# A change to a kernel

A Trainium2 kernel in raw Bass. Each change is traced through the code before it is run; then its result is given, and at the end why.

## The inputs

The reference program's inputs, by name, type and shape:

~~~text
L0_attn_x: float32 [8, 256, 128]
L0_attn_ln_g: float32 [128]
L0_attn_ln_b: float32 [128]
L0_attn_w1_w: float32 [128, 128]
L0_attn_w1_b: float32 [128]
L0_attn_v1_w: float32 [128, 128]
L0_attn_v1_b: float32 [128]
L0_attn_w2_w: float32 [128, 128]
L0_attn_w2_b: float32 [128]
L0_attn_conv_w: float32 [128, 1, 3]
L0_attn_A_log: float32 [128, 16]
L0_attn_D_skip: float32 [128]
L0_attn_W_dt: float32 [128, 128]
L0_attn_b_dt: float32 [128]
L0_attn_W_B: float32 [128, 16]
L0_attn_W_C: float32 [128, 16]
L0_ffn_Wqkv: float32 [6, 128, 3072]
L0_ffn_q_scale: float32 [6, 64]
L0_ffn_k_scale: float32 [6, 64]
L0_ffn_Wo: float32 [6, 1024, 128]
L0_ffn_ln_g: float32 [6, 128]
L0_ffn_ln_b: float32 [6, 128]
L0_ffn_W1: float32 [6, 128, 682]
L0_ffn_b1: float32 [6, 682]
L0_ffn_W2: float32 [6, 341, 128]
L0_ffn_b2: float32 [6, 128]
~~~

## The kernel

This version passes the check below. Parts that the changes do not touch are left out, as marked.

~~~python
from contextlib import ExitStack
import numpy as np
import concourse.bass as bass
from concourse import mybir
F32 = mybir.dt.float32
BF16 = mybir.dt.bfloat16
F32R = mybir.dt.float32r
ALU = mybir.AluOpType
ACT = mybir.ActivationFunctionType
AX = mybir.AxisListType
P = 128
BATCH, SEQ = 8, 256
HEADS, DH = 16, 64
PAIRS = HEADS // 2
WIN = 32
NWIN = SEQ // WIN
CHUNK_SEQS = 2
COLS = CHUNK_SEQS * SEQ
CHUNKS = BATCH // CHUNK_SEQS
TOKENS = BATCH * SEQ
DEPTH = 6
INNER = HEADS * DH
HIDDEN = int(P * 4 * 2 / 3)
HIDDEN_CUTS = [(a, min(P, HIDDEN - a)) for a in range(0, HIDDEN, P)]
STATES = 16
QK_SCALE = 8.0
EPS = 1e-5
SUBSTEPS = PAIRS
RING = 12
SCORES_LAG = SUBSTEPS + 2
PROBS_LAG = SCORES_LAG + 1
VALUES_LAG = SCORES_LAG + 2
V_LAG = 5
GROUPS = HEADS // 4
ITEM_WINS = CHUNK_SEQS * NWIN
NORM_ROWS = 2 * GROUPS
C_IDENT, C_CENTER, C_MEAN, C_SUMSEL = 0, P, 2 * P, 2 * P + 1
C_TABLES = C_SUMSEL + 64
C_STAY = C_TABLES + 4 * SEQ
C_MASK = C_STAY
C_SPREAD = C_MASK + NWIN * 2 * WIN
C_END = C_SPREAD + GROUPS * P
HEAD_ORDER = [32 * f + 16 * q + r for q in range(2) for f in range(2) for r in range(16)]
PARTNER = [(i + 16) % 32 for i in range(32)]
V_QS, V_QSR, V_KS, V_KSR, V_G, V_B, V_B2, V_BA, V_BG, V_END = 0, 1, 2, 3, 4, 5, 6, 7, 10, 13
M_G, M_B, M_W1B, M_V1B, M_W2B, M_D, M_BDT, M_CONV, M_ALOG, M_END = 0, 1, 2, 3, 4, 5, 6, 7, 10, 26
def norm_row(p, which):
    return 32 * (2 * (p % 2) + which) + 2 * (p // 2)
class Signal:
    def __init__(self, sem):
        self.sem, self.count = sem, 0
    def next(self, by=1):
        self.count += by
        return (self.sem, self.count)
class Queue:
    def __init__(self):
        self.ops, self.seen = [], {}
    def __call__(self, make, after=(), signal=None, by=1):
        for event in after:
# ... lines 60 to 62 left out
            if self.seen.get(sem, 0) < value:
                self.seen[sem] = value
                self.ops.append(lambda e, s=sem, v=value: e.wait_ge(s, v))
        if make is None:
            return None
# ... lines 68 to 70 left out
        event = signal.next(by)
        self.ops.append(lambda e: make(e).then_inc(signal.sem, by))
        return event
    def run(self, e):
        for op in self.ops:
            op(e)
def macaron_kernel(nc, x_in, consts_in, vec_in, mvec_in, wqkv_in, wo_in, w1_in, w2_in,
                   mw_in, wb_in, out):
    ctx = ExitStack()
    with ctx:
        def sb(name, shape, dt=F32):
            return ctx.enter_context(nc.sbuf_tensor(name, shape, dt))
        def bank(name):
            return ctx.enter_context(nc.psum_tensor(name, [P, COLS], F32))
        def sig(name):
            return Signal(ctx.enter_context(nc.semaphore(name)))
        consts = sb("consts", [P, C_STAY])
        ident = consts[:, C_IDENT:C_IDENT + P]
# ... lines 89 to 98 left out
        wqk_hi = sb("wqk_hi", [P, PAIRS, 2 * P], F32R)
        wqk_lo = sb("wqk_lo", [P, PAIRS, 2 * P], F32R)
# ... lines 101 to 107 left out
        qk_ring = [sb("q_ring", [P, RING, COLS]), sb("k_ring", [P, RING, COLS])]
        v_buf = sb("v_buf", [P, 2, 2 * NWIN, 4 * DH])
# ... lines 110 to 125 left out
        base_dram = nc.dram_tensor("base_dram", [P, TOKENS], F32).ap()
        proj = [bank("proj_q"), bank("proj_k")]
        scores = bank("scores")
        attp = [bank("attp0"), bank("attp1")]
        sums = bank("sums")
# ... lines 131 to 133 left out
        def S(name):
            if name not in by_name:
                by_name[name] = sig(name)
            return by_name[name]
        def barrier():
            for q in (pe, dve, act, pool, sp):
                q(None, [(s.sem, s.count) for s in by_name.values() if s.count])
        gen_state = {"n": 0, "read": [None, None]}
        def take_bank():
            i = gen_state["n"] % 2
            gen_state["n"] += 1
            return i, general[i], gen_state["read"][i]
        def bank_read(i, event):
            gen_state["read"][i] = event
        ev_const = sp(lambda e: e.dma_start(consts[:, :], consts_in[:, 0:C_STAY]), signal=S("consts_loaded"), by=16)
# ... lines 149 to 161 left out
        ev = None
# ... lines 163 to 172 left out
        last = {"centered_read": None, "rstd_read": None, "var_t_read": None}
        def norm_center(src, ready):
            i, g, free = take_bank()
            ev = pe(lambda e: e.matmul(g[:, :], center, src, start=True, stop=True),
                    [free, ready], signal=S("ln_centered"))
            ev = dve(lambda e: e.tensor_copy(centered[:, :], g[:, :]),
                     [ev, last["centered_read"]], signal=S("ln_center_kept"))
            bank_read(i, ev)
            return pool(lambda e: e.tensor_tensor(rstd[:, :], centered[:, :], centered[:, :], ALU.mult),
                        [ev, last["rstd_read"]], signal=S("ln_squared"))
        def norm_var(squared):
            i, g, free = take_bank()
            ev = pe(lambda e: e.matmul(g[:, :], mean, rstd[:, :], start=True, stop=True),
                    [free, squared], signal=S("ln_var"))
            ev = dve(lambda e: e.tensor_scalar(rstd[:, :], g[:, :], EPS, None, ALU.add),
                     [ev], signal=S("ln_var_kept"))
            bank_read(i, ev)
            ev = dve(lambda e: e.transpose(var_t.rearrange("p w k -> p (w k)"), rstd[:, :]),
                     [ev, last["var_t_read"]], signal=S("ln_var_turned"))
            return dve(lambda e: e.reciprocal(var_t[:, :, 0:1], var_t[:, :, 0:1]), [ev], signal=S("ln_inv"))
        def norm_root(inv):
            ev = act(lambda e: e.activation(var_t[:, :, 0:1], var_t[:, :, 0:1], ACT.Sqrt), [inv],
                     signal=S("ln_rstd"))
            ev = dve(lambda e: e.transpose(rstd[:, :], var_t[:, :, 0:1].broadcast_to([P, ITEM_WINS, WIN])),
                     [ev], signal=S("ln_rstd_turned"))
            last["var_t_read"] = ev
            return ev
        def norm_apply(ev, dst, gain=None, bias=None, dst_free=()):
            to = dst if gain is None else centered[:, :]
            ev = pool(lambda e: e.tensor_tensor(to, centered[:, :], rstd[:, :], ALU.mult),
                      [ev, *dst_free], signal=S("ln_scaled"))
            last["rstd_read"] = last["centered_read"] = ev
            if gain is not None:
                ev = pool(lambda e: e.tensor_scalar(dst, centered[:, :], gain, bias, ALU.mult, ALU.add),
                          [ev], signal=S("ln_affine"))
                last["centered_read"] = ev
            return ev
        xs_read = [None] * CHUNKS
        def shift_tokens(c, ready, x_wait=None):
            src = x[:, c * COLS:(c + 1) * COLS].rearrange("p (s t) -> p s t", s=CHUNK_SEQS)
            dst = xs[:, c * CHUNK_SEQS:(c + 1) * CHUNK_SEQS, :]
            act(lambda e: e.activation(dst[0:64, :, :], src[0:64, :, :], ACT.Copy),
                [ready, xs_read[c], ev_zero])
            return act(lambda e: e.activation(dst[64:P, :, 1:SEQ], src[64:P, :, 0:SEQ - 1], ACT.Copy),
                       signal=S("shifted_tokens"))
# ... lines 218 to 230 left out
        def stack(xs_ready):
# ... lines 232 to 245 left out
            def load_tables(layer):
                for which in range(2):
                    w_ready["sin", layer, which] = pool(
                        lambda e, which=which: e.tensor_scalar(sin_scaled[:, which, :], tables[:, 2 * which + 1, :],
                        vcol(layer, V_QSR + 2 * which), None, ALU.mult),
                        [slot_free["sin"][which], ev_vec, ev_const], signal=S("sin_scaled"))
            def load_v(layer):
                i = vround["n"] % 2
                vround["n"] += 1
                w_ready["wv", layer] = (i, sp(lambda e: e.dma_start(wv[:, i, :], wqkv_in[layer][:, 2 * INNER:]),
                                              [slot_free["wv"][i]], signal=S(f"wv{i}_loaded"), by=16))
            def load_wo(layer):
                src = wo_in[layer].rearrange("(p d) n -> d p n", d=P)
                w_ready["wo", layer] = sp(lambda e: e.dma_start(wo[:, :, :], src), [slot_free["wo"]],
                                          signal=S("wo_loaded"), by=16)
            def load_w1(layer):
                w_ready["w1", layer] = sp(lambda e: e.dma_start(w1[:, :], w1_in[layer]), [slot_free["w1"]],
                                          signal=S("w1_loaded"), by=16)
            def load_w2(layer):
                full = len(HIDDEN_CUTS) - 1
                src = w2_in[layer][0:full * P, :].rearrange("(j d) n -> d j n", d=P)
                sp(lambda e: e.dma_start(w2[:, 0:full, :], src), [slot_free["w2"]],
                   signal=S("w2_loaded"), by=16)
                a, n = HIDDEN_CUTS[-1]
                w_ready["w2", layer] = sp(lambda e: e.dma_start(w2[0:n, full, :], w2_in[layer][a:a + n, :]),
                                          signal=S("w2_loaded"), by=16)
            def vcol(layer, i):
                return vec[:, layer * V_END + i:layer * V_END + i + 1]
            def split_tokens(n):
                c, r = items[n][1], n % 2
                src = xs[:, c * CHUNK_SEQS:(c + 1) * CHUNK_SEQS, :].rearrange("p s t -> p (s t)")
                ev = act(lambda e: e.activation(xs_hi[:, r, :], src, ACT.Copy), [x_state[c], misc["xs_parts"][r]],
                         signal=S("xs_hi_made"))
                state[n]["xs"] = dve(lambda e: e.tensor_tensor(xs_lo[:, r, :], src, xs_hi[:, r, :].bitcast(F32),
                                     ALU.subtract), [ev], signal=S("xs_lo_made"))
# ... lines 281 to 294 left out
                def by_seq(a):
                    return a.rearrange("p (s t) -> p s t", s=CHUNK_SEQS)
                def both(a):
                    return a.unsqueeze(1).broadcast_to([P, CHUNK_SEQS, SEQ])
# ... lines 299 to 313 left out
            def sum_squares(n, couple):
                for j in range(4):
                    p, which = 2 * couple + j // 2, j % 2
                    sel = consts[:, C_SUMSEL + 30 - 2 * couple:C_SUMSEL + 62 - 2 * couple]
                    wait = [state[n]["sq", p, which]]
                    if couple == 0:
                        wait += [misc["sums_read"], ev_const]
                    ev = pe(lambda e, j=j, sel=sel: e.matmul(sums[32 * j:32 * j + 32, :], sel,
                            squares[:, j, :], start=(couple == 0), stop=(couple == PAIRS // 2 - 1)),
                            wait, signal=S("squares_summed") if j == 3 else None)
                misc["squares"] = [ev] * 4
                state[n]["sums"] = ev
            def invert_norms(n):
                ev = dve(lambda e: e.tensor_scalar(inv_norm[:, :], sums[:, :], 1e-24, None, ALU.max),
                         [state[n]["sums"], misc["inv_read"]], signal=S("sums_kept"))
                misc["sums_read"] = ev
                ev = dve(lambda e: e.transpose(norm_t.rearrange("p w h -> p (w h)"), inv_norm[:, :]),
                         [ev, misc["norm_t_read"]], signal=S("sums_turned"))
                used = norm_t[:, :, 0:NORM_ROWS]
                ev = dve(lambda e: e.reciprocal(used, used), [ev], signal=S("sums_inverted"))
                state[n]["inverted"] = ev
# ... lines 335 to 346 left out
            def turn_k_norms(n):
                ev = dve(lambda e: e.transpose(inv_norm[:, :], norm_t.rearrange("p w h -> p (w h)")),
                         [state[n]["k_root"]], signal=S("k_norms_turned"))
                misc["norm_t_read"] = state[n]["k_turned"] = ev
            def split_k_norms(n):
                ev = state[n]["k_turned"]
                ev = act(lambda e: e.activation(inv_hi[:, :], inv_norm[:, :], ACT.Copy),
                                         [ev, misc["inv_parts_read"]], signal=S("inv_hi_made"))
                state[n]["inv"] = misc["inv_read"] = dve(
                    lambda e: e.tensor_tensor(inv_lo[:, :], inv_norm[:, :], inv_hi[:, :].bitcast(F32), ALU.subtract),
                    [ev], signal=S("inv_lo_made"))
# ... lines 358 to 410 left out
            def spread_keys(y):
                return y.unsqueeze(2).broadcast_to([P, NWIN, 2 * WIN])
# ... lines 413 to 436 left out
            def attend_exp(n, s):
                y = probs[:, s % 2, :]
                state[n]["exp", s] = act(lambda e: e.activation(y, y, ACT.Exp), [state[n]["scaled", s]],
                                         signal=S("exponent"))
            def attend_probs(n, s):
                b = s % 2
                def cube(y):
                    return y.rearrange("p (w k) -> p w k", w=NWIN)
                ev = dve(lambda e: e.tensor_reduce(row_sum[:, b, :], cube(probs[:, b, :]), AX.X, ALU.add),
                         [state[n]["exp", s]], signal=S("row_sum"))
                ev = dve(lambda e: e.reciprocal(row_sum[:, b, :], row_sum[:, b, :]), [ev], signal=S("row_inv"))
                state[n]["p", s] = pool(lambda e: e.tensor_tensor(cube(probs[:, b, :]), cube(probs[:, b, :]),
                                        spread_keys(row_sum[:, b, :]), ALU.mult), [ev], signal=S("probs_done"))
            def attend_turn(n, s):
                b = s % 2
                ev = dve(lambda e: e.transpose(probs_t[:, b, :], probs[:, b, :]),
                         [state[n]["p", s], misc["probs_t_read"][b]], signal=S("probs_turned"))
                misc["probs_read"][b] = ev
                state[n]["pt", s] = ev
            def attend_values(n, s, blocks, done):
                group, seq = s // CHUNK_SEQS, s % CHUNK_SEQS
                b = s % 2
                for kb in blocks:
                    width = 2 * WIN if kb < NWIN - 1 else WIN
                    for h in range(4):
# ... lines 462 to 465 left out
                        ev = pe(lambda e, o=o, lhs=lhs, rhs=rhs, kb=kb: e.matmul(o, lhs, rhs, start=(kb == 0),
                                stop=True, skip_group_check=True),
                                [state[n]["pt", s], state[n]["v", (seq + 1) * NWIN // 2 - 1], *misc["attp"]],
                                signal=S("valued") if end else None)
                if not done:
                    return
                misc["probs_t_read"][b] = ev
                v_read[n % 2] = ev
                for j in range(2):
                    to = att[:, 2 * group + j, seq * SEQ:(seq + 1) * SEQ]
                    k = act(lambda e, j=j, to=to: e.activation(to, attp[j][:, 0:SEQ], ACT.Copy),
                            [ev, att_read[2 * group + j]], signal=S("att_kept"))
                    misc["attp"][j] = k
                state[n]["att"] = k
            def project_out(n, pairs):
                layer, c = items[n]
                i, g, free = take_bank()
                for p in pairs:
                    ev = pe(lambda e, p=p: e.matmul(g[:, :], wo[:, p, :], att[:, p, :], start=(p == pairs[0]),
                                                    stop=(p == pairs[-1])),
                            [free, w_ready["wo", layer], state[n]["att"]],
                            signal=S("out_projected") if p == pairs[-1] else None)
                for p in pairs:
                    att_read[p] = ev
                slot_free["wo"] = ev
                xc = x[:, c * COLS:(c + 1) * COLS]
                ev = dve(lambda e: e.tensor_tensor(xc, xc, g[:, :], ALU.add), [ev, x_state[c]],
                         signal=S("att_added"))
                bank_read(i, ev)
                if pairs[-1] < PAIRS - 1:
                    x_state[c] = ev
                    return
                x_state[c] = shift_tokens(c, ev)
                if c == CHUNKS - 1 and layer + 1 < DEPTH:
                    load_wo(layer + 1)
            def ffn_center(n):
                c = items[n][1]
                rhs = xs[:, c * CHUNK_SEQS:(c + 1) * CHUNK_SEQS, :]
                state[n]["lnsq"] = norm_center(rhs, x_state[c])
                xs_read[c] = (S("ln_centered").sem, S("ln_centered").count)
            def ffn_var(n):
                state[n]["lninv"] = norm_var(state[n]["lnsq"])
            def ffn_root(n):
                state[n]["lnroot"] = norm_root(state[n]["lninv"])
            def ffn_norm(n):
                layer = items[n][0]
                state[n]["xn"] = norm_apply(state[n]["lnroot"], centered[:, :], vcol(layer, V_G), vcol(layer, V_B))
            def ffn_gate(n, j):
                layer = items[n][0]
                a, m = HIDDEN_CUTS[j]
                i, g, free = take_bank()
                ev = pe(lambda e: e.matmul(g[0:m, :], w1[:, HIDDEN + a:HIDDEN + a + m], centered[:, :],
                        start=True, stop=True), [free, w_ready["w1", layer], state[n]["xn"]], signal=S("gate_done"))
                ev = act(lambda e: e.activation(hidden[0:m, j, :], g[0:m, :], ACT.Gelu,
                         bias=vcol(layer, V_BG + j)[0:m, :]), [ev, misc["hidden_read"]], signal=S("gelu_done"))
                bank_read(i, ev)
                state[n]["gate", j] = ev
            def ffn_value(n, j):
                layer = items[n][0]
                a, m = HIDDEN_CUTS[j]
                i, g, free = take_bank()
                ev = pe(lambda e: e.matmul(g[0:m, :], w1[:, a:a + m], centered[:, :], start=True, stop=True),
                        [free], signal=S("value_done"))
                last["centered_read"] = slot_free["w1"] = ev
                ev = dve(lambda e: e.scalar_tensor_tensor(out=hidden[0:m, j, :], in0=g[0:m, :],
                         scalar=vcol(layer, V_BA + j)[0:m, :], in1=hidden[0:m, j, :], op0=ALU.add, op1=ALU.mult),
                         [ev, state[n]["gate", j]], signal=S("hidden_done"))
                bank_read(i, ev)
                state[n]["hidden"] = ev
                if j == len(HIDDEN_CUTS) - 1 and items[n][1] == CHUNKS - 1 and layer + 1 < DEPTH:
                    load_w1(layer + 1)
            def ffn_out(n):
                layer, c = items[n]
                i, g, free = take_bank()
                for j, (a, m) in enumerate(HIDDEN_CUTS):
                    ev = pe(lambda e, j=j, m=m: e.matmul(g[:, :], w2[0:m, j, :], hidden[0:m, j, :],
                            start=(j == 0), stop=(j == len(HIDDEN_CUTS) - 1)),
                            [free, w_ready["w2", layer], state[n]["hidden"]],
                            signal=S("ffn_done") if j == len(HIDDEN_CUTS) - 1 else None)
                misc["hidden_read"] = slot_free["w2"] = ev
                xc = x[:, c * COLS:(c + 1) * COLS]
                ev = dve(lambda e: e.scalar_tensor_tensor(out=xc, in0=g[:, :], scalar=vcol(layer, V_B2), in1=xc,
                         op0=ALU.add, op1=ALU.add), [ev, x_state[c]], signal=S("ffn_added"))
                bank_read(i, ev)
                x_state[c] = shift_tokens(c, ev)
                if c == CHUNKS - 1 and layer + 1 < DEPTH:
                    load_w2(layer + 1)
            load_v(0)
# ... lines 554 to 559 left out
            N = len(items)
# ... lines 561 to 565 left out
            after_k = {-3: [lambda n: project_out(n, (0, 1))], -1: [lambda n: project_out(n, (2, 3))]}
            end = {6: [ffn_var]}
            def stage_c(t, pieces):
                for k, stages in pieces.items():
                    n = (t - k) // SUBSTEPS - 2
                    if (t - k) % SUBSTEPS == 0 and 0 <= n < N:
                        for stage in stages:
                            stage(n)
            def at(t, lag):
                n, p = divmod(t - lag, SUBSTEPS)
                return (n, p) if 0 <= n < N else None
            for t in range(SUBSTEPS * (N + 3) + 6):
                n, p = divmod(t, SUBSTEPS)
                now = at(t, 0)
                if p == 0 and now and n and items[n][1] == 0:
                    load_tables(items[n][0])
                stage_c(t, early)
                norms_due = p == 1 and 0 <= n - 1 < N
                if norms_due:
                    invert_norms(n - 1)
                if scores_at := at(t, SCORES_LAG):
                    attend_scores(*scores_at)
                if p % 2 == 0:
                    m, couple = (n, p // 2 - 1) if p else (n - 1, PAIRS // 2 - 1)
                    if 0 <= m < N and couple >= 0:
                        sum_squares(m, couple)
                if now:
# ... lines 593 to 595 left out
                    project(n, p, 0)
                if scores_at and p % 2 == 0:
                    spread_k_norms(scores_at[0], scores_at[1] // 2)
                if v_at := at(t, V_LAG):
# ... lines 600 to 610 left out
                if values_at := at(t, VALUES_LAG):
                    attend_values(*values_at, range(0, NWIN // 2), False)
                stage_c(t, middle)
                stage_c(t, late)
                if values_at:
                    attend_values(*values_at, range(NWIN // 2, NWIN), True)
                if norms_due:
                    split_k_norms(n - 1)
# ... lines 619 to 623 left out
                if scores_at:
                    attend_exp(*scores_at)
                stage_c(t, end)
                if now:
                    layer, c = items[n]
                    if c == CHUNKS - 1 and layer + 1 < DEPTH:
                        load_pair(layer + 1, p)
                        if p == 0:
                            load_v(layer + 1)
                if now and n < N - 1 and p == SUBSTEPS - 2:
                    state[n + 1] = {}
                    split_tokens(n + 1)
            return x_state
        def layer_norm(c, ready, dst, gain=None, bias=None):
            sq = norm_center(x[:, c * COLS:(c + 1) * COLS], ready)
            return norm_apply(norm_root(norm_var(sq)), dst, gain, bias)
        def half_step(ready, load_first):
            stored = [sp(lambda e, c=c: e.dma_start(base_dram[:, c * COLS:(c + 1) * COLS],
                      x[:, c * COLS:(c + 1) * COLS]), [ready[c]], signal=S("base_stored"), by=16)
                      for c in range(CHUNKS)]
            xs_ready = []
            for c in range(CHUNKS):
                ev = layer_norm(c, ready[c], x[:, c * COLS:(c + 1) * COLS]) if False else None
                sq = norm_center(x[:, c * COLS:(c + 1) * COLS], ready[c])
                ev = norm_apply(norm_root(norm_var(sq)), x[:, c * COLS:(c + 1) * COLS], dst_free=[stored[-1]])
                xs_ready.append(shift_tokens(c, ev))
            ends = stack(xs_ready)
            done = []
            for c in range(CHUNKS):
                base = qk_ring[0][:, c, :]
                ev = sp(lambda e, c=c, base=base: e.dma_start(base, base_dram[:, c * COLS:(c + 1) * COLS]),
                        [stored[-1], *ring_read[0]], signal=S(f"base{c}_loaded"), by=16)
                xc = x[:, c * COLS:(c + 1) * COLS]
                done.append(dve(lambda e, xc=xc, base=base: e.scalar_tensor_tensor(out=xc, in0=xc, scalar=0.5,
                            in1=base, op0=ALU.mult, op1=ALU.add), [ev, ends[c]], signal=S("half_added")))
                for w in (0, 1):
                    ring_read[w] = [done[-1]] * RING
            return done
        def scan_block():
            barrier()
            pool_a = [qk_ring[0][:, i, :] for i in range(RING)]
            pool_b = [qk_ring[1][:, i, :] for i in range(RING)]
            xn, u, z, dt, dtu, acc, e1, ln1, gate, corr = pool_a[:10]
            decay = [pool_b[0], pool_b[1]]
            drive = [pool_b[2], pool_b[3]]
            hstate = [pool_b[4], pool_b[5]]
            hc = [pool_b[6], pool_b[7]]
            padded = v_buf[:, 0, 0:3, :].rearrange("p w c -> p (w c)")[:, 0:CHUNK_SEQS * (SEQ + 2)]\
                .rearrange("p (s t) -> p s t", s=CHUNK_SEQS)
            mw = v_buf[:, 1, 0:2, :].rearrange("p w c -> p (w c)")[:, 0:4 * P].rearrange("p (m n) -> p m n", m=4)
            wbc = v_buf[:, 1, 2, 0:2 * STATES]
            mvec = v_buf[:, 1, 3, 0:M_END]
            neg_a = v_buf[:, 1, 4, 0:STATES]
            def mcol(i):
                return mvec[:, i:i + 1]
            sp(lambda e: e.dma_start(mw, mw_in.rearrange("m d n -> d m n")), signal=S("m_loaded"), by=16)
            sp(lambda e: e.dma_start(wbc, wb_in), signal=S("m_loaded"), by=16)
            ev_m = sp(lambda e: e.dma_start(mvec, mvec_in), signal=S("m_loaded"), by=16)
            act(lambda e: e.activation(neg_a, mvec[:, M_ALOG:M_ALOG + STATES], ACT.Exp), [ev_m],
                signal=S("m_a"))
            ev_a = act(lambda e: e.mul(neg_a, neg_a, -1.0), [(S("m_a").sem, S("m_a").count)], signal=S("m_a"))
            ev_pad = pool(lambda e: e.memset(padded, 0.0), signal=S("m_pad"))
            acc_read = dtu_read = None
            rd = {"drive": [None, None], "hc": [None, None], "h": [None, None], "decay": [None, None]}
            done = []
            chain = S("m_dve")
            def D(make, after=()):
                return dve(make, [*after, (chain.sem, chain.count)] if chain.count else after, signal=chain)
            for c in range(CHUNKS):
                xc = x[:, c * COLS:(c + 1) * COLS]
                prev = done[-1] if done else None
                ev = layer_norm(c, prev, xn)
                sq = norm_center(xn, ev)
                ev = norm_apply(norm_root(norm_var(sq)), xn, mcol(M_G), mcol(M_B))
                def linear(m, rhs, ready):
                    i, g, free = take_bank()
                    return i, g, pe(lambda e: e.matmul(g[:, :], mw[:, m, :], rhs, start=True, stop=True),
                                    [free, ready, ev_m], signal=S("m_linear"))
                ev_xn = ev
                i, g, ev = linear(0, xn, ev_xn)
                g3 = g[:, :].rearrange("p (s t) -> p s t", s=CHUNK_SEQS)
                ev = D(lambda e, g3=g3: e.tensor_scalar(padded[:, :, 1:SEQ + 1], g3, mcol(M_W1B), None, ALU.add),
                       [ev, ev_pad])
                bank_read(i, ev)
                u3 = u.rearrange("p (s t) -> p s t", s=CHUNK_SEQS)
                D(lambda e: e.tensor_scalar(u3, padded[:, :, 0:SEQ], mcol(M_CONV), None, ALU.mult), [ev_m])
                D(lambda e: e.scalar_tensor_tensor(out=u3, in0=padded[:, :, 1:SEQ + 1], scalar=mcol(M_CONV + 1),
                  in1=u3, op0=ALU.mult, op1=ALU.add))
                ev = D(lambda e: e.scalar_tensor_tensor(out=u3, in0=padded[:, :, 2:SEQ + 2], scalar=mcol(M_CONV + 2),
                       in1=u3, op0=ALU.mult, op1=ALU.add))
                ev_u = act(lambda e: e.activation(u, u, ACT.Silu), [ev], signal=S("m_u"))
                i, g, ev = linear(1, xn, ev_xn)
                ev_gate = act(lambda e, g=g: e.activation(gate, g[:, :], ACT.Silu, bias=mcol(M_V1B)), [ev],
                              signal=S("m_gate"))
                bank_read(i, ev_gate)
                i, g, ev = linear(2, u, ev_u)
                ev = D(lambda e, g=g: e.tensor_scalar(z, g[:, :], mcol(M_BDT), None, ALU.add), [ev])
                bank_read(i, ev)
                ev = D(lambda e: e.scalar_tensor_tensor(out=e1, in0=z, scalar=-1.0, in1=z, op0=ALU.mult, op1=ALU.min))
                ev = act(lambda e: e.activation(e1, e1, ACT.Exp), [ev], signal=S("m_exp"))
                ev_w = D(lambda e: e.tensor_scalar(corr, e1, 1.0, None, ALU.add), [ev])
                ev_l = act(lambda e: e.activation(ln1, corr, ACT.Ln), [ev_w], signal=S("m_ln"))
                D(lambda e: e.scalar_tensor_tensor(out=corr, in0=corr, scalar=1.0, in1=e1, op0=ALU.subtract,
                  op1=ALU.subtract), [ev_l])
                D(lambda e: e.tensor_tensor(ln1, ln1, corr, ALU.subtract))
                ev_dt = D(lambda e: e.scalar_tensor_tensor(out=dt, in0=z, scalar=0.0, in1=ln1, op0=ALU.max,
                          op1=ALU.add))
                ev_dtu = D(lambda e: e.tensor_tensor(dtu, dt, u, ALU.mult), [ev_u])
                ev_acc = pool(lambda e: e.tensor_scalar(acc, u, mcol(M_D), None, ALU.mult), [ev_u, acc_read],
                              signal=S("m_acc"))
                for s in range(STATES):
                    b = s % 2
                    ev_dec = act(lambda e, s=s, b=b: e.activation(decay[b], dt, ACT.Exp, scale=neg_a[:, s:s + 1]),
                                 [ev_dt, ev_a, rd["decay"][b]], signal=S("m_decay"))
                    i, g, free = take_bank()
                    ev = pe(lambda e, s=s, g=g: e.matmul(g[:, :], wbc[:, s:s + 1].broadcast_to([P, P]), u,
                            start=True, stop=True), [free, ev_u, ev_m], signal=S("m_b"))
                    ev = dve(lambda e, b=b, g=g: e.tensor_tensor(drive[b], dtu, g[:, :], ALU.mult),
                             [ev, ev_dtu, rd["drive"][b]], signal=S("m_drive"))
                    bank_read(i, ev)
                    for q in range(CHUNK_SEQS):
                        cut = slice(q * SEQ, (q + 1) * SEQ)
                        ev_h = dve(lambda e, b=b, cut=cut: e.tensor_tensor_scan(hstate[b][:, cut], decay[b][:, cut],
                                   drive[b][:, cut], 0.0, ALU.mult, ALU.add), [ev, ev_dec, rd["h"][b]],
                                   signal=S("m_scan"))
                    rd["decay"][b] = rd["drive"][b] = ev_h
                    i, g, free = take_bank()
                    ev = pe(lambda e, s=s, g=g: e.matmul(g[:, :], wbc[:, STATES + s:STATES + s + 1].broadcast_to([P, P]),
                            u, start=True, stop=True), [free], signal=S("m_c"))
                    ev = dve(lambda e, b=b, g=g: e.tensor_tensor(hc[b], hstate[b], g[:, :], ALU.mult),
                             [ev, ev_h, rd["hc"][b]], signal=S("m_hc"))
                    rd["h"][b] = ev
                    bank_read(i, ev)
                    ev_acc = pool(lambda e, b=b: e.tensor_tensor(acc, acc, hc[b], ALU.add), [ev, ev_acc],
                                  signal=S("m_acc"))
                    rd["hc"][b] = ev_acc
                ev = D(lambda e: e.tensor_tensor(acc, acc, gate, ALU.mult), [ev_acc, ev_gate])
                i, g, ev = linear(3, acc, ev)
                acc_read = ev
                ev = D(lambda e, g=g, xc=xc: e.scalar_tensor_tensor(out=xc, in0=g[:, :], scalar=mcol(M_W2B), in1=xc,
                       op0=ALU.add, op1=ALU.add), [ev])
                bank_read(i, ev)
                done.append(ev)
            barrier()
            return done
        ready = half_step(x_ready, True)
        ready = scan_block()
        ready = half_step(ready, False)
        barrier()
        out_tiles = out.rearrange("b (h p) d -> p (b h) d", p=P)
        stage_out = qk_ring[1][:, 0:4, :].rearrange("p r (h d) -> p (r h) d", d=P)
        for c in range(CHUNKS):
            i, g, free = take_bank()
            for j in range(4):
                ev = pe(lambda e, c=c, j=j, g=g: e.transpose(g[:, j * P:(j + 1) * P],
                        x[:, (4 * c + j) * P:(4 * c + j + 1) * P], ident), [free, ready[c]],
                        signal=S("out_turned") if j == 3 else None)
            ev = dve(lambda e, c=c, g=g: e.tensor_copy(stage_out[:, 4 * c:4 * c + 4, :],
                     g[:, :].rearrange("p (h d) -> p h d", d=P)), [ev], signal=S("out_kept"))
            bank_read(i, ev)
            ev_out = sp(lambda e, c=c: e.dma_start(out_tiles[:, 4 * c:4 * c + 4, :], stage_out[:, 4 * c:4 * c + 4, :]),
                        [ev], signal=S("out_stored"), by=16)
        sp(None, [ev_out])
        block = ctx.enter_context(nc.Block())
        @block.sync
        def _(e):
            sp.run(e)
        @block.tensor
        def _(e):
            pe.run(e)
        @block.vector
        def _(e):
            dve.run(e)
        @block.scalar
        def _(e):
            act.run(e)
        @block.gpsimd
        def _(e):
            pool.run(e)
def constants():
    f = np.float32
    c = np.zeros((P, C_END), f)
    c[:, C_IDENT:C_IDENT + P] = np.eye(P, dtype=f)
    c[:, C_CENTER:C_CENTER + P] = np.eye(P, dtype=f) - f(1 / P)
    c[:, C_MEAN] = f(1 / P)
    c[np.arange(P), C_SUMSEL + 30 + np.arange(P) // DH] = 1
    half = np.arange(0, DH, 2, dtype=f)
    inv_freq = (f(1) / f(10000) ** (half / f(DH))).astype(f)
    t = np.arange(SEQ, dtype=f)
    freqs = t[:, None] * inv_freq[None, :]
    freqs = np.concatenate([freqs, freqs], -1)
    base = ((half + f(0.4 * DH)) / f(1.4 * DH)).astype(f)
    power = ((t - SEQ // 2) / f(WIN // 2)).astype(f)
    scale = base[None, :] ** power[:, None]
    scale = np.concatenate([scale, scale], -1).astype(f)
    inv = (f(1) / scale).astype(f)
    sign = np.where(np.arange(DH) < DH // 2, f(-1), f(1))
    tables = [np.cos(freqs) * scale, np.sin(freqs) * scale * sign, np.cos(freqs) * inv, np.sin(freqs) * inv * sign]
    for i, y in enumerate(tables):
        c[:, C_TABLES + i * SEQ:C_TABLES + (i + 1) * SEQ] = np.tile(y.T[HEAD_ORDER].astype(f), (2, 1))
    i = np.arange(P)[:, None, None] % WIN
    w = np.arange(NWIN)[None, :, None]
    j = np.arange(2 * WIN)[None, None, :]
    seen = np.where(j < WIN, (j >= i) & (w > 0), j - WIN <= i)
    c[:, C_MASK:C_SPREAD] = np.where(seen, f(0), f(-1e30)).reshape(P, -1)
    for head in range(HEADS):
        c[norm_row(head // 2, 1) + head % 2, C_SPREAD + head * WIN:C_SPREAD + (head + 1) * WIN] = 1
    return c
def kernel(**inputs):
    import concourse.bacc as bacc
    from concourse.bass_utils import run_bass_kernel_spmd
    a = {k: np.ascontiguousarray(v) for k, v in inputs.items()}
    vec = np.zeros((P, DEPTH, V_END), np.float32)
    for at, name in ((V_QS, "q_scale"), (V_KS, "k_scale")):
        s = a["L0_ffn_" + name]
        swapped = np.concatenate([s[:, DH // 2:], s[:, :DH // 2]], 1)
        vec[:, :, at] = np.concatenate([s[:, HEAD_ORDER]] * 2, 1).T
        vec[:, :, at + 1] = np.concatenate([swapped[:, HEAD_ORDER]] * 2, 1).T
    vec[:, :, V_G], vec[:, :, V_B], vec[:, :, V_B2] = a["L0_ffn_ln_g"].T, a["L0_ffn_ln_b"].T, a["L0_ffn_b2"].T
    for j, (s, n) in enumerate(HIDDEN_CUTS):
        vec[:n, :, V_BA + j] = a["L0_ffn_b1"][:, s:s + n].T
        vec[:n, :, V_BG + j] = a["L0_ffn_b1"][:, HIDDEN + s:HIDDEN + s + n].T
    m = "L0_attn_"
    mvec = np.concatenate([np.stack([a[m + k] for k in ("ln_g", "ln_b", "w1_b", "v1_b", "w2_b", "D_skip", "b_dt")], 1),
                           a[m + "conv_w"][:, 0, :], a[m + "A_log"]], 1)
    wqkv = a["L0_ffn_Wqkv"].reshape(DEPTH, P, 3, HEADS, DH)
    wqkv = np.concatenate([wqkv[:, :, 0:2][..., HEAD_ORDER], wqkv[:, :, 2:3]], 2).reshape(DEPTH, P, 3 * INNER)
    arrays = {
        "x": a[m + "x"], "consts": constants(), "vec": vec.reshape(P, -1), "mvec": np.ascontiguousarray(mvec),
        "wqkv": wqkv, "wo": a["L0_ffn_Wo"], "w1": a["L0_ffn_W1"], "w2": a["L0_ffn_W2"],
        "mw": np.stack([a[m + k] for k in ("w1_w", "v1_w", "W_dt", "w2_w")]),
        "wb": np.ascontiguousarray(np.concatenate([a[m + "W_B"], a[m + "W_C"]], 1)),
    }
    nc = bacc.Bacc("TRN2", target_bir_lowering=False, num_devices=1)
    args = [nc.dram_tensor(f"in_{k}", v.shape, mybir.dt.from_np(v.dtype), kind="ExternalInput").ap() for k, v in arrays.items()]
    out = nc.dram_tensor("out", a[m + "x"].shape, F32, kind="ExternalOutput").ap()
    macaron_kernel(nc, *args, out)
    r = run_bass_kernel_spmd(nc, [{f"in_{k}": v for k, v in arrays.items()}], core_ids=[0])
    return r.results[0]["out"]
~~~

## The check

Each version is built for the chip and then run in the instruction-level simulator with its race detector on. The run must end, and the outputs must be finite and agree with the reference within bounds. A version can fail by a data race, a semaphore race, a deadlock, NaN or inf, wrong values, a read of memory that it has not written, or a refusal by the build. The simulator fills memory that was never written with NaN and refuses most reads of bytes that still belong to an earlier tile.

## Change 1, to the kernel above

~~~diff
--- before.py
+++ after.py
@@ -661,17 +661,18 @@
             return done
         def scan_block():
             barrier()
-            pool_a = [qk_ring[0][:, i, :] for i in range(RING)]
-            pool_b = [qk_ring[1][:, i, :] for i in range(RING)]
-            xn, u, z, dt, dtu, acc, e1, ln1, gate, corr = pool_a[:10]
-            decay = [pool_b[0], pool_b[1]]
-            drive = [pool_b[2], pool_b[3]]
-            hstate = [pool_b[4], pool_b[5]]
-            hc = [pool_b[6], pool_b[7]]
+            tiles = [qk_ring[k][:, i, :] for k in (0, 1) for i in range(RING)]
+            xn, z, e1, ln1, corr, y = tiles[0:6]
+            u, dt, dtu, gate = tiles[6:8], tiles[8:10], tiles[10:12], tiles[12:14]
+            decay, drive, hstate, hc, c_kept = (tiles[14 + 2 * k:16 + 2 * k] for k in range(5))
+            bc_hi = [wqk_hi[:, k:k + 2, :].rearrange("p a c -> p (a c)") for k in (1, 3)]
+            bc_lo = [wqk_lo[:, k:k + 2, :].rearrange("p a c -> p (a c)") for k in (1, 3)]
+            row_sel = wqk_hi[:, 0, 0:2 * STATES]
+            b_bank, c_bank, acc_bank = proj, attp, [scores, sums]
             padded = v_buf[:, 0, 0:3, :].rearrange("p w c -> p (w c)")[:, 0:CHUNK_SEQS * (SEQ + 2)]\
                 .rearrange("p (s t) -> p s t", s=CHUNK_SEQS)
-            mw = v_buf[:, 1, 0:2, :].rearrange("p w c -> p (w c)")[:, 0:4 * P].rearrange("p (m n) -> p m n", m=4)
-            wbc = v_buf[:, 1, 2, 0:2 * STATES]
+            mw = v_buf[:, 1, 0:2, :].rearrange("p w c -> p (w c)").rearrange("p (m n) -> p m n", m=4)
+            wbc = v_buf[:, 1, 2, 0:P]
             mvec = v_buf[:, 1, 3, 0:M_END]
             neg_a = v_buf[:, 1, 4, 0:STATES]
             def mcol(i):
@@ -679,91 +680,150 @@
             sp(lambda e: e.dma_start(mw, mw_in.rearrange("m d n -> d m n")), signal=S("m_loaded"), by=16)
             sp(lambda e: e.dma_start(wbc, wb_in), signal=S("m_loaded"), by=16)
             ev_m = sp(lambda e: e.dma_start(mvec, mvec_in), signal=S("m_loaded"), by=16)
-            act(lambda e: e.activation(neg_a, mvec[:, M_ALOG:M_ALOG + STATES], ACT.Exp), [ev_m],
-                signal=S("m_a"))
-            ev_a = act(lambda e: e.mul(neg_a, neg_a, -1.0), [(S("m_a").sem, S("m_a").count)], signal=S("m_a"))
+            ev = act(lambda e: e.activation(neg_a, mvec[:, M_ALOG:M_ALOG + STATES], ACT.Exp), [ev_m],
+                     signal=S("m_a"))
+            ev_a = act(lambda e: e.mul(neg_a, neg_a, -1.0), [ev], signal=S("m_a"))
             ev_pad = pool(lambda e: e.memset(padded, 0.0), signal=S("m_pad"))
-            acc_read = dtu_read = None
-            rd = {"drive": [None, None], "hc": [None, None], "h": [None, None], "decay": [None, None]}
-            done = []
+            ev_sel = dve(lambda e: e.tensor_copy(row_sel, ident[:, 0:2 * STATES]), signal=S("m_sel"))
+            rd = {k: [None, None] for k in ("decay", "drive", "h", "hc", "c_kept", "b_bank", "c_bank", "acc", "u",
+                                            "dt", "dtu", "gate", "bc")}
+            rd["xn"] = None
+            made = {}
+            done = [None] * CHUNKS
             chain = S("m_dve")
             def D(make, after=()):
                 return dve(make, [*after, (chain.sem, chain.count)] if chain.count else after, signal=chain)
-            for c in range(CHUNKS):
+            def linear(m, rhs, waits):
+                i, g, free = take_bank()
+                return i, g, pe(lambda e: e.matmul(g[:, :], mw[:, m, :], rhs, start=True, stop=True),
+                                [free, ev_m, *waits], signal=S("m_linear"))
+            def prepare(c):
+                k = c % 2
                 xc = x[:, c * COLS:(c + 1) * COLS]
-                prev = done[-1] if done else None
-                ev = layer_norm(c, prev, xn)
-                sq = norm_center(xn, ev)
-                ev = norm_apply(norm_root(norm_var(sq)), xn, mcol(M_G), mcol(M_B))
-                def linear(m, rhs, ready):
-                    i, g, free = take_bank()
-                    return i, g, pe(lambda e: e.matmul(g[:, :], mw[:, m, :], rhs, start=True, stop=True),
-                                    [free, ready, ev_m], signal=S("m_linear"))
+                ev = rd["xn"]
+                for gain, bias in ((None, None), (mcol(M_G), mcol(M_B))):
+                    sq = norm_center(xc if gain is None else xn, ev)
+                    yield
+                    var = norm_var(sq)
+                    yield
+                    ev = norm_apply(norm_root(var), xn, gain, bias, dst_free=[rd["xn"]])
+                    yield
                 ev_xn = ev
-                i, g, ev = linear(0, xn, ev_xn)
+                i, g, ev = linear(0, xn, [ev_xn])
                 g3 = g[:, :].rearrange("p (s t) -> p s t", s=CHUNK_SEQS)
-                ev = D(lambda e, g3=g3: e.tensor_scalar(padded[:, :, 1:SEQ + 1], g3, mcol(M_W1B), None, ALU.add),
+                yield
+                ev = D(lambda e: e.tensor_scalar(padded[:, :, 1:SEQ + 1], g3, mcol(M_W1B), None, ALU.add),
                        [ev, ev_pad])
                 bank_read(i, ev)
-                u3 = u.rearrange("p (s t) -> p s t", s=CHUNK_SEQS)
-                D(lambda e: e.tensor_scalar(u3, padded[:, :, 0:SEQ], mcol(M_CONV), None, ALU.mult), [ev_m])
+                i, g, ev = linear(1, xn, [ev_xn])
+                rd["xn"] = ev
+                ev_gate = act(lambda e, g=g: e.activation(gate[k], g[:, :], ACT.Silu, bias=mcol(M_V1B)),
+                              [ev, rd["gate"][k]], signal=S("m_gate"))
+                bank_read(i, ev_gate)
+                yield
+                u3 = u[k].rearrange("p (s t) -> p s t", s=CHUNK_SEQS)
+                D(lambda e: e.tensor_scalar(u3, padded[:, :, 0:SEQ], mcol(M_CONV), None, ALU.mult),
+                  [ev_m, rd["u"][k]])
                 D(lambda e: e.scalar_tensor_tensor(out=u3, in0=padded[:, :, 1:SEQ + 1], scalar=mcol(M_CONV + 1),
                   in1=u3, op0=ALU.mult, op1=ALU.add))
                 ev = D(lambda e: e.scalar_tensor_tensor(out=u3, in0=padded[:, :, 2:SEQ + 2], scalar=mcol(M_CONV + 2),
                        in1=u3, op0=ALU.mult, op1=ALU.add))
-                ev_u = act(lambda e: e.activation(u, u, ACT.Silu), [ev], signal=S("m_u"))
-                i, g, ev = linear(1, xn, ev_xn)
-                ev_gate = act(lambda e, g=g: e.activation(gate, g[:, :], ACT.Silu, bias=mcol(M_V1B)), [ev],
-                              signal=S("m_gate"))
-                bank_read(i, ev_gate)
-                i, g, ev = linear(2, u, ev_u)
-                ev = D(lambda e, g=g: e.tensor_scalar(z, g[:, :], mcol(M_BDT), None, ALU.add), [ev])
-                bank_read(i, ev)
-                ev = D(lambda e: e.scalar_tensor_tensor(out=e1, in0=z, scalar=-1.0, in1=z, op0=ALU.mult, op1=ALU.min))
-                ev = act(lambda e: e.activation(e1, e1, ACT.Exp), [ev], signal=S("m_exp"))
-                ev_w = D(lambda e: e.tensor_scalar(corr, e1, 1.0, None, ALU.add), [ev])
-                ev_l = act(lambda e: e.activation(ln1, corr, ACT.Ln), [ev_w], signal=S("m_ln"))
+                ev_u = act(lambda e: e.activation(u[k], u[k], ACT.Silu), [ev], signal=S("m_u"))
+                yield
+                i, g, ev_z = linear(2, u[k], [ev_u])
+                j, g2, free = take_bank()
+                ev = pe(lambda e: e.matmul(g2[:, :], wbc, u[k], start=True, stop=True), [free], signal=S("m_bc"))
+                yield
+                ev_z = D(lambda e, g=g: e.tensor_scalar(z, g[:, :], mcol(M_BDT), None, ALU.add), [ev_z])
+                bank_read(i, ev_z)
+                ev_e = D(lambda e: e.scalar_tensor_tensor(out=e1, in0=z, scalar=-1.0, in1=z, op0=ALU.mult,
+                         op1=ALU.min))
+                ev_e = act(lambda e: e.activation(e1, e1, ACT.Exp), [ev_e], signal=S("m_exp"))
+                ev = act(lambda e: e.activation(bc_hi[k], g2[:, :], ACT.Copy), [ev, rd["bc"][k]],
+                         signal=S("m_bc_hi"))
+                yield
+                ev = D(lambda e: e.tensor_tensor(bc_lo[k], g2[:, :], bc_hi[k].bitcast(F32), ALU.subtract), [ev])
+                bank_read(j, ev)
+                made["bc", c] = ev
+                ev = D(lambda e: e.tensor_scalar(corr, e1, 1.0, None, ALU.add), [ev_e])
+                ev = act(lambda e: e.activation(ln1, corr, ACT.Ln), [ev], signal=S("m_ln"))
+                yield
                 D(lambda e: e.scalar_tensor_tensor(out=corr, in0=corr, scalar=1.0, in1=e1, op0=ALU.subtract,
-                  op1=ALU.subtract), [ev_l])
+                  op1=ALU.subtract), [ev])
                 D(lambda e: e.tensor_tensor(ln1, ln1, corr, ALU.subtract))
-                ev_dt = D(lambda e: e.scalar_tensor_tensor(out=dt, in0=z, scalar=0.0, in1=ln1, op0=ALU.max,
-                          op1=ALU.add))
-                ev_dtu = D(lambda e: e.tensor_tensor(dtu, dt, u, ALU.mult), [ev_u])
-                ev_acc = pool(lambda e: e.tensor_scalar(acc, u, mcol(M_D), None, ALU.mult), [ev_u, acc_read],
-                              signal=S("m_acc"))
+                yield
+                made["dt", c] = D(lambda e: e.scalar_tensor_tensor(out=dt[k], in0=z, scalar=0.0, in1=ln1,
+                                  op0=ALU.max, op1=ALU.add), [rd["dt"][k]])
+                made["dtu", c] = D(lambda e: e.tensor_tensor(dtu[k], dt[k], u[k], ALU.mult), [rd["dtu"][k]])
+                made["gate", c] = ev_gate
+            def finish(c):
+                k = c % 2
+                xc = x[:, c * COLS:(c + 1) * COLS]
+                yield
+                yield
+                ev = D(lambda e: e.scalar_tensor_tensor(out=y, in0=u[k], scalar=mcol(M_D), in1=acc_bank[k][:, :],
+                       op0=ALU.mult, op1=ALU.add), [made["acc", c], rd["y"] if "y" in rd else None])
+                rd["acc"][k] = rd["u"][k] = ev
+                ev = D(lambda e: e.tensor_tensor(y, y, gate[k], ALU.mult), [made["gate", c]])
+                rd["gate"][k] = ev
+                i, g, ev = linear(3, y, [ev])
+                rd["y"] = ev
+                yield
+                done[c] = D(lambda e: e.scalar_tensor_tensor(out=xc, in0=g[:, :], scalar=mcol(M_W2B), in1=xc,
+                            op0=ALU.add, op1=ALU.add), [ev])
+                bank_read(i, done[c])
+            def spread_row(g, row, k, waits, signal):
+                sel = row_sel[:, row:row + 1].broadcast_to([P, P])
+                pe(lambda e: e.matmul(g[:, :], sel, bc_lo[k], start=True, stop=False), [ev_sel, *waits])
+                return pe(lambda e: e.matmul(g[:, :], sel, bc_hi[k], start=False, stop=True), signal=signal)
+            for step in prepare(0):
+                pass
+            for c in range(CHUNKS):
+                k = c % 2
+                beside = []
+                if c:
+                    beside.append(finish(c - 1))
+                if c + 1 < CHUNKS:
+                    beside.append(prepare(c + 1))
+                summed = []
+                def add_state(s):
+                    b = s % 2
+                    rd["hc"][b] = made["acc", c] = pe(
+                        lambda e: e.matmul(acc_bank[k][:, :], ident, hc[b], start=(s == 0), stop=(s == STATES - 1)),
+                        [made["hc", s], rd["acc"][k]], signal=S("m_acc"))
                 for s in range(STATES):
                     b = s % 2
-                    ev_dec = act(lambda e, s=s, b=b: e.activation(decay[b], dt, ACT.Exp, scale=neg_a[:, s:s + 1]),
-                                 [ev_dt, ev_a, rd["decay"][b]], signal=S("m_decay"))
-                    i, g, free = take_bank()
-                    ev = pe(lambda e, s=s, g=g: e.matmul(g[:, :], wbc[:, s:s + 1].broadcast_to([P, P]), u,
-                            start=True, stop=True), [free, ev_u, ev_m], signal=S("m_b"))
-                    ev = dve(lambda e, b=b, g=g: e.tensor_tensor(drive[b], dtu, g[:, :], ALU.mult),
-                             [ev, ev_dtu, rd["drive"][b]], signal=S("m_drive"))
-                    bank_read(i, ev)
+                    ev_b = spread_row(b_bank[b], s, k, [made["bc", c], rd["b_bank"][b]], S("m_b"))
+                    ev_c = spread_row(c_bank[b], STATES + s, k, [rd["c_bank"][b]], S("m_c"))
+                    rd["bc"][k] = ev_c
+                    ev_dec = act(lambda e, s=s, b=b: e.activation(decay[b], dt[k], ACT.Exp, scale=neg_a[:, s:s + 1]),
+                                 [made["dt", c], ev_a, rd["decay"][b]], signal=S("m_decay"))
+                    rd["dt"][k] = ev_dec
+                    ev = dve(lambda e, b=b: e.tensor_tensor(drive[b], dtu[k], b_bank[b][:, :], ALU.mult),
+                             [ev_b, made["dtu", c], rd["drive"][b]], signal=S("m_drive"))
+                    rd["b_bank"][b] = rd["dtu"][k] = ev
                     for q in range(CHUNK_SEQS):
                         cut = slice(q * SEQ, (q + 1) * SEQ)
                         ev_h = dve(lambda e, b=b, cut=cut: e.tensor_tensor_scan(hstate[b][:, cut], decay[b][:, cut],
                                    drive[b][:, cut], 0.0, ALU.mult, ALU.add), [ev, ev_dec, rd["h"][b]],
                                    signal=S("m_scan"))
                     rd["decay"][b] = rd["drive"][b] = ev_h
-                    i, g, free = take_bank()
-                    ev = pe(lambda e, s=s, g=g: e.matmul(g[:, :], wbc[:, STATES + s:STATES + s + 1].broadcast_to([P, P]),
-                            u, start=True, stop=True), [free], signal=S("m_c"))
-                    ev = dve(lambda e, b=b, g=g: e.tensor_tensor(hc[b], hstate[b], g[:, :], ALU.mult),
-                             [ev, ev_h, rd["hc"][b]], signal=S("m_hc"))
-                    rd["h"][b] = ev
-                    bank_read(i, ev)
-                    ev_acc = pool(lambda e, b=b: e.tensor_tensor(acc, acc, hc[b], ALU.add), [ev, ev_acc],
-                                  signal=S("m_acc"))
-                    rd["hc"][b] = ev_acc
-                ev = D(lambda e: e.tensor_tensor(acc, acc, gate, ALU.mult), [ev_acc, ev_gate])
-                i, g, ev = linear(3, acc, ev)
-                acc_read = ev
-                ev = D(lambda e, g=g, xc=xc: e.scalar_tensor_tensor(out=xc, in0=g[:, :], scalar=mcol(M_W2B), in1=xc,
-                       op0=ALU.add, op1=ALU.add), [ev])
-                bank_read(i, ev)
-                done.append(ev)
+                    ev = act(lambda e, b=b: e.activation(c_kept[b], c_bank[b][:, :], ACT.Copy),
+                             [ev_c, rd["c_kept"][b]], signal=S("m_c_kept"))
+                    rd["c_bank"][b] = ev
+                    ev = pool(lambda e, b=b: e.tensor_tensor(hc[b], hstate[b], c_kept[b], ALU.mult),
+                              [ev, ev_h, rd["hc"][b]], signal=S("m_hc"))
+                    rd["h"][b] = rd["c_kept"][b] = made["hc", s] = ev
+                    if s:
+                        add_state(s - 1)
+                    if beside and next(beside[0], "end") == "end":
+                        beside.pop(0)
+                add_state(STATES - 1)
+                for rest in beside:
+                    for step in rest:
+                        pass
+            for step in finish(CHUNKS - 1):
+                pass
             barrier()
             return done
         ready = half_step(x_ready, True)
@@ -852,7 +912,7 @@
         "x": a[m + "x"], "consts": constants(), "vec": vec.reshape(P, -1), "mvec": np.ascontiguousarray(mvec),
         "wqkv": wqkv, "wo": a["L0_ffn_Wo"], "w1": a["L0_ffn_W1"], "w2": a["L0_ffn_W2"],
         "mw": np.stack([a[m + k] for k in ("w1_w", "v1_w", "W_dt", "w2_w")]),
-        "wb": np.ascontiguousarray(np.concatenate([a[m + "W_B"], a[m + "W_C"]], 1)),
+        "wb": np.ascontiguousarray(np.concatenate([a[m + "W_B"], a[m + "W_C"]] * (P // (2 * STATES)), 1)),
     }
     nc = bacc.Bacc("TRN2", target_bir_lowering=False, num_devices=1)
     args = [nc.dram_tensor(f"in_{k}", v.shape, mybir.dt.from_np(v.dtype), kind="ExternalInput").ap() for k, v in arrays.items()]
~~~

### Trace

1. The hunks, in order.
- Buffers: 24 ring tiles replace the named ones. `u`, `dt`, `dtu`, `gate` become pairs, `bc_hi`/`bc_lo` alias `wqk_hi`/`wqk_lo` slots 1:3 and 3:5, and `row_sel` sits in `wqk_hi` slot 0. PSUM banks `proj`, `attp`, `scores`, `sums` become `b_bank`, `c_bank`, `acc_bank`. `wbc` widens to P columns.
- Setup: `ev_sel` is added on `m_sel`, with a larger `rd`, plus `made`; `done` becomes `[None] * CHUNKS`.
- Generators `prepare(c)` and `finish(c)` replace straight code and are stepped once per state `s`. `spread_row` and `add_state` are added.
- State loop: drive reads `b_bank`, C is copied to SBUF by the scalar engine, Pool multiplies, and PE accumulates.
- Host: `wb` is tiled to 128 columns.

2. Tiles. Indices run 0:6, 6:8, 8:10, 10:12, 12:14, then 14+2k up to 24, which is 2*RING = 24. So `dt[0]`, `dt[1]` are tiles 8 and 9 (q ring slots 8 and 9), and `dtu[0]`, `dtu[1]` are tiles 10 and 11. `mw` needs 2*256 = 512 = 4*128 columns, which fits. `wqk_hi[:, 3:5, :]` gives 512 columns = COLS. The host repeats 32 columns 4 times, giving 128 for `wbc`. All shapes agree.

3. Operand legality. Pool's new multiply reads `hstate`, `c_kept` and writes `hc`, all SBUF. C leaves PSUM through `e.activation(c_kept[b], c_bank[b][:, :], ACT.Copy)`, so Pool touches no PSUM. Drive and `finish` each take one PSUM tensor input, within the one-PSUM-input limit of the Trainium skill's PSUM page. `spread_row` pairs F32R with F32R, and the accumulation pairs `ident` with `hc`, both F32. The leading `barrier()` orders the aliased weight slots and banks behind the half step.

4. When do the lambdas run? `self.ops.append(lambda e: make(e).then_inc(signal.sem, by))` stores `make`; `run(e)` calls it inside the Block, after the whole kernel body has been traced. A lambda therefore sees the final value of any free variable that its enclosing scope later rebinds. Which new lambdas have one?

5. `prepare` and `finish`. Each call owns its `k`, `xc`, `u3`, `g3`, `g2`. Where `g` is rebound in `prepare`, the lambdas carry `g=g`; `g3` and `g2` are assigned once. `finish` assigns `g` once. `linear` and `spread_row` hold per-call arguments, `k` included. These all close.

6. The state loop. It stands directly in `scan_block`, where `k = c % 2` is rebound for each chunk. Three lambdas read that `k` without binding it:
- `lambda e, s=s, b=b: e.activation(decay[b], dt[k], ACT.Exp, ...)`
- `lambda e, b=b: e.tensor_tensor(drive[b], dtu[k], b_bank[b][:, :], ALU.mult)`
- in `add_state`, `lambda e: e.matmul(acc_bank[k][:, :], ident, hc[b], ...)`

The comprehensions' `k` are separate scopes. The last rebinding is c = 3, so `k` = 1 when the queues run. For all four chunks the instructions read `dt[1]`, `dtu[1]` and write `acc_bank[1]` = `sums`. The waits and `rd` entries, however, were evaluated during tracing with the intended `k`.

7. Chunk 0, first trips. Decay for s = 0 waits for `made["dt", 0]`, but reads tile 9, which holds ring contents of the half step. `dt[0]` is written and never read by decay. The bytes were presumably written by the ring's earlier use; the lines of `project` are left out. Either way the value is not chunk 0's dt.

8. Chunk 0, late trips. `beside` holds only `prepare(1)`. Its yields are six for the two norms, then seven more: after linear 0, the gate, the Silu, the `m_bc` matmul, `bc_hi`, `ln1`, `corr`. That is 13 yields, so the 14th `next`, at s = 13, issues `made["dt", 1] = D(... out=dt[k] ...)` with k = 1, waiting on the chain and on `rd["dt"][1]`, which is None. DVE writes tile 9 here, after its scans of s = 13.

9. Is that write ordered with decay s = 14, which really reads tile 9? Decay s = 14 on the scalar engine waits for `made["dt", 0]`, `ev_a` and `rd["decay"][0]`, the scan of s = 12. None of these follows the write. Ahead of it on its queue stands the `c_kept` copy of s = 13, which waits on PE and on Pool's product of s = 11. Those too lie before the write.

In the other direction, the DVE write waits on the `m_dve` chain, and the scans before it need only decays up to s = 13. So decay s = 14 and the write of `dt[1]` are unordered, and decay s = 15 likewise waits only for the scan of s = 13, which precedes the write. This is a data race in SBUF on the first chunk.

10. `dtu[1]` is written by DVE just after and read by the DVE drive of s = 14, whose waits are `ev_b`, `made["dtu", 0]` and the scan of s = 12. No wait covers that read-after-write, and the Trainium skill's Vector engine page says the pipeline drain does not make a same-engine read-after-write safe.

11. The accumulator. `finish(0)` has its own k = 0 and reads `scores`, which no chunk's accumulation reaches. In chunk 2, `add_state(1)` writes `sums` waiting on the s = 1 product and `rd["acc"][0]`, while `finish(1)` reads `sums` on DVE at its third `next`, s = 2. PE's `m_b` of s = 2 orders only `add_state(0)` before that read. `add_state(1)` is free against it, a second conflict, this one in a PSUM bank.

12. Other places. `add_state(s - 1)` lags Pool by one state, and `rd["hc"]` guards `hc` before it is rewritten two states later; the waits name true events. `rd["bc"][k]` and `rd["b_bank"][b]` are evaluated at trace time and `spread_row` binds its own `k`, so these close. No wait names an event issued later, so no cycle appears.

13. Weighing. Wrong numbers are certain: three chunks use the wrong dt, and chunks 0 and 2 lose their accumulation. They would be seen only in a comparison of outputs. Decay of stale ring data could also overflow in `Exp`, depending on data. The unordered pair of step 9 is present in every build and lies in the first chunk, where the race detector would meet it before any output comparison. The forecast is a data race, with overflow or wrong values as the lesser alternatives.

Verdict before the run: it fails with a data race (chance of passing: 3 in 100).

### Result

The version produced NaN or inf.

~~~text
NonfiniteError: dt.float32@q_ring_set+4608:[[6144, 128], [1, 512]]_acted has 1642 nonfinite elements, 2.5054931640625%
~~~

## Trying a fix

Steps 6 and 7 found it. `q_ring_set+4608` is 9 * 512, so the activated operand is tile 9, `dt[1]`, read through the late-bound `k`; its `Exp` gave the 1642 nonfinite elements. The repair must bind `k` at issue in all three lambdas step 6 lists.

~~~diff
--- before.py
+++ after.py
@@ -790,5 +790,5 @@
                     b = s % 2
                     rd["hc"][b] = made["acc", c] = pe(
-                        lambda e: e.matmul(acc_bank[k][:, :], ident, hc[b], start=(s == 0), stop=(s == STATES - 1)),
+                        lambda e, k=k: e.matmul(acc_bank[k][:, :], ident, hc[b], start=(s == 0), stop=(s == STATES - 1)),
                         [made["hc", s], rd["acc"][k]], signal=S("m_acc"))
                 for s in range(STATES):
@@ -797,8 +797,8 @@
                     ev_c = spread_row(c_bank[b], STATES + s, k, [rd["c_bank"][b]], S("m_c"))
                     rd["bc"][k] = ev_c
-                    ev_dec = act(lambda e, s=s, b=b: e.activation(decay[b], dt[k], ACT.Exp, scale=neg_a[:, s:s + 1]),
+                    ev_dec = act(lambda e, s=s, b=b, k=k: e.activation(decay[b], dt[k], ACT.Exp, scale=neg_a[:, s:s + 1]),
                                  [made["dt", c], ev_a, rd["decay"][b]], signal=S("m_decay"))
                     rd["dt"][k] = ev_dec
-                    ev = dve(lambda e, b=b: e.tensor_tensor(drive[b], dtu[k], b_bank[b][:, :], ALU.mult),
+                    ev = dve(lambda e, b=b, k=k: e.tensor_tensor(drive[b], dtu[k], b_bank[b][:, :], ALU.mult),
                              [ev_b, made["dtu", c], rd["drive"][b]], signal=S("m_drive"))
                     rd["b_bank"][b] = rd["dtu"][k] = ev
~~~

Each instruction now uses the chunk's own `dt`, `dtu` and accumulator bank, the ones its waits already describe, so the stale read and the unordered accesses both go. No storage or semaphore is added. What could still show is a fault hidden so far: the hi/lo split's precision, or an unprinted use of the borrowed `wqk` slots. The printed waits cover every reuse of a pair, and the barriers enclose the block, so a pass is likely. Chance of passing: 88 in 100.

The patched version passed the check.

The pass confirms that binding `k` when each lambda is made removes the nonfinite result and that no further fault fails the check; the version was not run on a chip. It does not test the three bindings one by one. The patch cures the fault, adds no wait, and gives up no part of the change. The printed lines show no other stored lambda that needs the same mending.

## Why change 1 failed

The rule is Python's, visible in the code: `Queue` stores `make` and `run` calls it after tracing, so a free variable has its last value. Before the change, the state loop used single `dt`, `dtu` and `acc` buffers whose names were never rebound, and bound `s`, `b`, `g` and `cut` as defaults. A chip would compute with the same wrong operands, so harm there follows from the code.

The trace in hindsight. Steps 6 and 7 reached the cause; step 13 misranked it. It said the race lies "in the first chunk, where the race detector would meet it before any output comparison", and left overflow as a lesser alternative. But step 8 puts the conflicting write at s = 13, while step 7's decays read slot 9 from s = 0. Step 13's "They would be seen only in a comparison of outputs" is false: the check names NaN or inf as a failure of its own, and the message reports an activation's result. A true `dt` is a softplus, so with negative `neg_a` its exponent stays at or below 0. Nothing printed keeps the leftover nonnegative, and asking its sign would have shown the overflow risk first.

Step 13's "three chunks use the wrong dt" is false: chunks 1 and 3 have `k` = 1, so only 0 and 2 do. Chunk 1's sum is also overwritten in `sums` by chunk 2, which step 13 omits: by step 11, `add_state(0)` of chunk 2 is ordered before `finish(1)` reads. The conflicts of steps 9 to 11 were not run to a report; all come from the same unbound `k`, and the patched version binds it.

To carry over. When instruction lambdas are stored and run after tracing, check every free variable that its enclosing scope rebinds after the lambda is made, in a loop or not, then ask what the earliest instruction reads with the final value and whether `Exp` of those leftovers stays finite.
